# A change to a kernel

A Trainium2 kernel in raw Bass. Each change is traced through the code before it is run; then its result is given, and at the end why.

## The inputs

From the reference program:

~~~python
kernel_name = 'mk_lm_tower_d1_tok_ids256_r4_1c4cf9'
~~~

The reference program's inputs, by name, type and shape:

~~~text
x: int32 [8, 256]
L0_tok_byte_embed: float32 [64, 32]
L0_tok_channel_embed: float32 [4, 32]
L0_tok_start_token: float32 [32]
L0_tok_in_w: float32 [64, 32]
L0_tok_in_b: float32 [64]
L0_tok_conv_w: float32 [6, 64, 64, 3]
L0_tok_conv_b: float32 [6, 64]
L0_tok_pw_w: float32 [6, 64, 64]
L0_tok_pw_b: float32 [6, 64]
L0_tok_out1_w: float32 [64, 64]
L0_tok_out1_b: float32 [64]
L0_tok_out2_w: float32 [64, 64]
L0_tok_out2_b: float32 [64]
L0_attn_Q: float32 [8, 64, 64]
L0_attn_E: float32 [8, 64, 64]
L0_ffn_ln1_w: float32 [64]
L0_ffn_ln2_w: float32 [64]
L0_ffn_wq: float32 [64, 64]
L0_ffn_wk: float32 [32, 64]
L0_ffn_wv: float32 [32, 64]
L0_ffn_wo: float32 [64, 64]
L0_ffn_router_w: float32 [8, 64]
L0_ffn_w1: float32 [8, 170, 64]
L0_ffn_w2: float32 [8, 64, 170]
L0_ffn_w3: float32 [8, 170, 64]
~~~

## The kernel

This version passes the check below. Parts that the changes do not touch are left out, as marked.

~~~python
import concourse.bass as bass
from concourse import mybir
from contextlib import ExitStack
import numpy as np
B, T, C, V, EMB = 8, 256, 64, 64, 32
LAYERS, TAPS, PAD = 6, 3, 64
HEADS = 8
NH, NKV, HD = 4, 2, 16
NE, HID, MAIN = 8, 170, 128
REM = HID - MAIN
PAIRS, TILES, P = 4, 16, 128
CH = NE + NE // 2
NEG = -1e30
ATT_SCALE, FFN_SCALE, HH_SCALE = 64.0, 16.0, 4.0
def tower(nc, x, tcn_w, tcn_b, out2_b, emb, in_b, attn_q, attn_e, qkv_w, wo_t, ln1, ln2, router,
          w1m, w1r, w3m, w3r, w2m, w2r, cos_t, sin_t, out):
    f32, f16, bf16, i32 = mybir.dt.float32, mybir.dt.float16, mybir.dt.bfloat16, mybir.dt.int32
    ALU = mybir.AluOpType
    ACT = mybir.ActivationFunctionType
    AX = mybir.AxisListType.X
    NBLK = 3 * LAYERS + LAYERS + 2
    ctx = ExitStack()
    with ctx:
        def sb(name, shape, dt=f32):
            return ctx.enter_context(nc.sbuf_tensor(name, shape, dt))
        def sem(name):
            return ctx.enter_context(nc.semaphore(name))
        bank = [ctx.enter_context(nc.psum_tensor(f"bank{i}", [P, 512], f32)) for i in range(8)]
        NW, NX = NBLK * P, 4 * (PAD + T)
# ... lines 30 to 54 left out
        L = sb("L", [P, TILES, V])
# ... lines 56 to 60 left out
        s2 = sb("s2", [P, 2, 4, 2, V])
        shl = sb("shl", [P, 2, 4, 4, V], f16)
# ... lines 63 to 65 left out
        sTs = sb("sTs", [P, TILES, P], f16)
# ... lines 67 to 71 left out
        RING = 6
# ... lines 73 to 84 left out
        NWO = NH * C + NH
# ... lines 86 to 118 left out
        ge = sqr[:, 0, :, :].rearrange("p a (i j) -> p a i j", j=NE)
        gt = sqr[:, 1, :, :].rearrange("p a (i j) -> p a i j", j=NE)
        lowidx = sb("lowidx", [P, NE, NE])
        gate = sb("gate", [P, TILES, NE])
        sil = qT[:, :, 3, :]
        moe = qst[:, :, :, :, :, :].rearrange("p a b c d e -> p (a b c d e)")[:, 0:4 * 2 * NE * C].bitcast(f32) \
            .rearrange("p (a e c) -> p a e c", a=4, e=NE)
        fin = L
        names = ["ld_tok", "ld_emb", "ld_tcn0", "ld_tcn1", "ld_attn", "ld_ffn", "ld_w1", "ld_w3", "ld_w2", "stored",
                 "gchain", "consts", "memz", "bd_zero", "vchain", "embc_ready", "table_ps", "table_ready",
                 "onehot_ready", "emb_ps", "x_ready", "conv_ps", "hid_ready", "out_gelu", "pw_ps", "pw_gelu", "out1_ps",
                 "logits_ps", "logits_read", "lsub_ready", "exp_ready", "lsum_ready", "ln_ready", "var_ready", "rstd_ready",
                 "s_ready", "shl_ready", "h_ready", "tr32_ps", "tr16_ps", "sTs_ready", "twice_ready", "bdT_ready", "bdS_ready",
                 "M_ps", "M_ready", "q_ps", "q_ready", "om_ps", "om_ready", "o_ps", "o_ready", "o_high", "o_low", "e_ps", "h2_ready",
                 "var2_ready", "rstd2_ready", "q1_ready", "rinv_ready", "hr_ready", "hsplit_ready", "trh_ps", "hTs_ready",
                 "qkv_ps", "rope_ready", "parts2_ready", "v_ready", "split_ready", "stk_ps", "stk_ready", "p1_ps", "max_ready",
                 "nms_ready", "nmT_ps", "nmT_ready", "p2_ps", "exp2_ready", "y_ps", "y_ready", "yT_ps", "yT_ready",
                 "wo_ps", "x2_ready", "ym_ready", "ss_ready", "r2_ready", "fs_ready", "fsplit_ready", "trf_ps", "fTs_ready",
                 "rt_ps", "rexp_in", "rexp_ready", "gate_ready", "a_ps", "b_ps", "sil_ready", "hh_ready", "w2_ps",
                 "mix_ready", "fin_ready", "wts_ready", "w1cast", "w2_scaled", "w2_cast", "hx_ready", "hi_ready", "lo_ready", "wt_zero_low", "wt_zero_high"]
        S = {n: sem(n) for n in names}
        QKV_BANK = (5, 5, 2, 0)
        STACK_B = {(0, 0): 6, (0, 1): 7, (2, 1): 8, (2, 2): 9, (3, 0): 10, (3, 1): 11, (4, 1): 12, (4, 2): 13,
                   (5, 0): 14, (5, 1): 15}
        GATE_STEPS = ((6, 7, 8), (12, 13, 14), (36, 37, 38), (39, 46, 47))
        def stack_bank(g):
            return g % 2 if g < 6 else 1
        block = ctx.enter_context(nc.Block())
        def xrows(half):
            return x[4 * half:4 * half + 4, 0:T - 1]
# ... lines 149 to 202 left out
        def _(pool):
            n = [0]
            def link(ins):
                n[0] += 1
                ins.then_inc(S["gchain"], 1)
                pool.wait_ge(S["gchain"], n[0])
            made = [0]
            def const(ins):
                made[0] += 1
                ins.then_inc(S["consts"], 1)
                pool.wait_ge(S["consts"], made[0])
# ... lines 214 to 255 left out
            def split(dst, src, ready):
                link(nc.gpsimd.tensor_copy(dst[:, :, 0, :], src))
                nc.gpsimd.tensor_tensor(dst[:, :, 1, :], src, dst[:, :, 0, :], ALU.subtract).then_inc(S[ready], 1)
            def inverse_root(dst, src, p, before, ready):
                g4 = slice(4 * p, 4 * p + 4)
                pool.wait_ge(S[before], p + 1)
                nc.gpsimd.tensor_tensor(stat[:, dst, g4], stat[:, src, g4], neghalf[:, 0:4], ALU.pow) \
                    .then_inc(S[ready], 1)
            def variance_root(p):
                inverse_root(4, 3, p, "var_ready", "rstd_ready")
            def first_split(p):
                pool.wait_ge(S["s_ready"], p + 1)
                if p >= 2:
                    pool.wait_ge(S["M_ps"], p - 1)
                split(shl[:, p % 2, :, 1:3, :], s2[:, p % 2, :, 0, :], "shl_ready")
            def first_h(p):
                g4 = slice(4 * p, 4 * p + 4)
                pool.wait_ge(S["ln_ready"], 1)
                nc.gpsimd.tensor_tensor(h[:, g4, :], L[:, g4, :], stat[:, 1, g4].unsqueeze(2)
                                        .to_broadcast([P, 4, V]), ALU.subtract).then_inc(S["h_ready"], 1)
            def variance2_root(p):
                inverse_root(12, 11, p, "var2_ready", "rstd2_ready")
            def square2_root(p):
                inverse_root(6, 5, p, "q1_ready", "rinv_ready")
            def second_split(p):
                pool.wait_ge(S["hr_ready"], p + 1)
                if p:
                    pool.wait_ge(S["trh_ps"], p)
                split(shlB[:, :, :, :], hrB[:, :, :], "hsplit_ready")
            def third_root(p):
                inverse_root(8, 7, p, "ss_ready", "r2_ready")
            def third_split(p):
                pool.wait_ge(S["fs_ready"], p + 1)
                if p >= 2:
                    pool.wait_ge(S["trf_ps"], p - 1)
                split(shl[:, p % 2, :, 1:3, :], s2[:, p % 2, :, 0, :], "fsplit_ready")
            def head_sum(b):
                pool.wait_ge(S["ym_ready"], 2 * b + 2)
                m = ym[:, b % 2, :, :, :]
                link(nc.gpsimd.tensor_tensor(m[:, :, 0:2, :], m[:, :, 0:2, :], m[:, :, 2:4, :], ALU.add))
                link(nc.gpsimd.tensor_tensor(m[:, :, 0, :], m[:, :, 0, :], m[:, :, 1, :], ALU.add))
                nc.gpsimd.tensor_tensor(x2[:, 2 * b:2 * b + 2, :], m[:, :, 0, :], xf[:, 2 * b:2 * b + 2, :],
                                        ALU.add).then_inc(S["x2_ready"], 1)
                pool.wait_ge(S["x2_ready"], b + 1)
            def both_rows(p):
                g4 = slice(4 * p, 4 * p + 4)
                nc.gpsimd.tensor_tensor(hx[:, g4, :], h[:, g4, :], x2[:, g4, :], ALU.add).then_inc(S["hx_ready"], 1)
                pool.wait_ge(S["hx_ready"], p + 1)
            def low_part(u):
                v, i = u // 3, u % 3
                pool.wait_ge(S["hi_ready"], u + 1)
                if v >= 3:
                    pool.wait_ge(S["w2_ps"], 4 * (v - 2))
                nc.gpsimd.tensor_tensor(hhx[:, v % 3, 1, i, :], hh[:, u % RING, :], hhx[:, v % 3, 0, i, :],
                                        ALU.subtract).then_inc(S["lo_ready"], 1)
                pool.wait_ge(S["lo_ready"], u + 1)
            pool.wait_ge(S["w2_scaled"], 2)
            for i, (dst, src) in enumerate(((w2h, w2s), (w2xh, w2x))):
                link(nc.gpsimd.tensor_copy(dst[:, 0, :, :], src))
                nc.gpsimd.tensor_tensor(dst[:, 1, :, :], src, dst[:, 0, :, :], ALU.subtract).then_inc(S["w2_cast"], 1)
                pool.wait_ge(S["w2_cast"], i + 1)
            variance_root(0)
            first_split(0)
            variance_root(1)
            def pair_parts(p):
                pool.wait_ge(S["rope_ready"], 1)
                pool.wait_ge(S["stk_ps"], 4 * (p - 1))
                r6 = rope[:, :, :].rearrange("p a (n e) -> p a n e", e=HD)
                t6 = rot[:, :, :].rearrange("p a (n e) -> p a n e", e=HD)
                d_ = qst[:, p % 2, :, :, :, :]
                q_, k_ = slice(0, 4), slice(4, 6)
                link(nc.gpsimd.tensor_copy(d_[:, :, :, 0, :], r6))
                link(nc.gpsimd.tensor_tensor(t6, r6, d_[:, :, :, 0, :], ALU.subtract))
                link(nc.gpsimd.tensor_copy(d_[:, :, q_, 3, :], t6[:, :, q_, :]))
                link(nc.gpsimd.tensor_copy(d_[:, :, k_, 1, :], t6[:, :, k_, :]))
                link(nc.gpsimd.tensor_tensor(d_[:, :, q_, 5, :], t6[:, :, q_, :], d_[:, :, q_, 3, :], ALU.subtract))
                link(nc.gpsimd.tensor_tensor(d_[:, :, k_, 2, :], t6[:, :, k_, :], d_[:, :, k_, 1, :], ALU.subtract))
                for i, (heads, dst, src) in enumerate(((q_, 1, 0), (q_, 2, 0), (q_, 4, 3), (k_, 3, 0), (k_, 5, 0),
                                                       (k_, 4, 1))):
                    nc.gpsimd.tensor_copy(d_[:, :, heads, dst, :], d_[:, :, heads, src, :]) \
                        .then_inc(S["parts2_ready"], 1)
                    pool.wait_ge(S["parts2_ready"], i + 1)
            def low_rows(g):
                pool.wait_ge(S["o_high"], g + 1)
                nc.gpsimd.tensor_tensor(oTx[:, g % 2, 1, :, :], oT[:, g % 2, :, :], oTx[:, g % 2, 0, :, :],
                                        ALU.subtract).then_inc(S["o_low"], 1)
                pool.wait_ge(S["o_low"], g + 1)
            for g in range(TILES):
# ... lines 344 to 346 left out
                if s == 0 and p + 1 < PAIRS:
                    first_split(p + 1)
                if g == 4:
                    first_h(0)
# ... lines 351 to 383 left out
        def _(act):
            def conv_gelu(l, p):
                act.wait_ge(S["conv_ps"], PAIRS * l + p + 1)
                if l:
                    act.wait_ge(S["pw_ps"], PAIRS * (l - 1) + p + 1)
                nc.scalar.activation(hid1[:, p, :], bank[p][:, 0:T], ACT.Gelu,
                                     bias=bt[:, l:l + 1]).then_inc(S["hid_ready"], 1)
            def pw_gelu(l, p):
                act.wait_ge(S["pw_ps"], PAIRS * l + p + 1)
                if l:
                    act.wait_ge(S["x_ready"], PAIRS * l + p + 1)
                nc.scalar.activation(hid2[:, p, :], bank[4 + p][:, 0:T], ACT.Gelu,
                                     bias=bt[:, LAYERS + l:LAYERS + l + 1]).then_inc(S["pw_gelu"], 1)
            def out_gelu(p):
                act.wait_ge(S["out1_ps"], p + 1)
                nc.scalar.activation(hid1[:, p, :], bank[p][:, 0:T], ACT.Gelu,
                                     bias=bt[:, 2 * LAYERS:2 * LAYERS + 1]).then_inc(S["out_gelu"], 1)
            act.wait_ge(S["ld_tcn0"], 64)
            for l in range(LAYERS - 1):
# ... lines 403 to 419 left out
            def exponentials(p):
                act.wait_ge(S["lsub_ready"], p + 1)
                if p >= 2:
                    act.wait_ge(S["lsum_ready"], p - 1)
                nc.scalar.activation(ex[:, p % 2, :, :], L[:, 4 * p:4 * p + 4, :], ACT.Exp) \
                    .then_inc(S["exp_ready"], 1)
            def chunk_rows(p):
                act.wait_ge(S["s_ready"], p + 1)
                act.wait_ge(S["consts"], 9)
                for src in range(2):
                    for dst in range(2):
                        sq = slice(64 * src, 64 * src + 64)
                        dq = slice(64 * dst, 64 * dst + 64)
                        o = bdS[dq, 8 * p:8 * p + 8, dq].rearrange("p (a cc) i -> p a cc i", cc=2)[:, :, src, :]
                        r = nc.scalar.copy(o, s2[sq, p % 2, :, dst, :])
                r.then_inc(S["bdS_ready"], 1)
            def rows_twice(p):
                act.wait_ge(S["shl_ready"], p + 1)
                nc.scalar.copy(shl[:, p % 2, :, 0:4:3, :], shl[:, p % 2, :, 1:3, :]) \
                    .then_inc(S["twice_ready"], 1)
            def turned_rows(p):
                act.wait_ge(S["tr32_ps"], p + 1)
                for hf in range(2):
                    q = slice(64 * hf, 64 * hf + 64)
                    r = nc.scalar.copy(bdT[q, 8 * p:8 * p + 8, q], bank[0][q, :].rearrange("p (a u) -> p a u", u=64))
                r.then_inc(S["bdT_ready"], 1)
                act.wait_ge(S["tr16_ps"], p + 1)
                nc.scalar.copy(sTs[:, 4 * p:4 * p + 4, :].rearrange("p a b -> p (a b)"),
                               bank[1][:, 0:256].bitcast(f16)).then_inc(S["sTs_ready"], 1)
            def outer_out(p):
                act.wait_ge(S["M_ps"], p + 1)
                for hf in range(2):
                    q = slice(64 * hf, 64 * hf + 64)
                    r = nc.scalar.copy(bdM[q, 2 * p:2 * p + 2, :, q],
                                       bank[1][q, 0:384].rearrange("p (b k j) -> p b k j", b=2, k=3))
                r.then_inc(S["M_ready"], 1)
            def q_out(p, a):
                act.wait_ge(S["q_ps"], 4 * p + a + 1)
                if p >= 2:
                    act.wait_ge(S["o_ps"], 4 * (p - 1))
                nc.scalar.mul(qT[:, p % 2, a, :], bank[2 + a % 2][:, :], 1.0 / ATT_SCALE).then_inc(S["q_ready"], 1)
            def o_out(g):
                act.wait_ge(S["o_ps"], g + 1)
                if g >= 2:
                    act.wait_ge(S["o_low"], g - 1)
                nc.scalar.mul(oT[:, g % 2, :, :].rearrange("p a (cc t) -> p cc a t", cc=2),
                              bank[6][:, :].rearrange("p (cc a t) -> p cc a t", cc=2, a=4), 1.0 / ATT_SCALE) \
                    .then_inc(S["o_ready"], 1)
                act.wait_ge(S["o_ready"], g + 1)
                if g >= 2:
                    act.wait_ge(S["e_ps"], g - 1)
                nc.scalar.copy(oTx[:, g % 2, 0, :, :], oT[:, g % 2, :, :]).then_inc(S["o_high"], 1)
            def h_rows(p):
                act.wait_ge(S["trh_ps"], p + 1)
                nc.scalar.copy(hTs[:, 4 * p:4 * p + 4, :].rearrange("p a b -> p (a b)"),
                               bank[QKV_BANK[p]][:, 0:256].bitcast(f16)).then_inc(S["hTs_ready"], 1)
            def stacked(g):
                act.wait_ge(S["stk_ps"], g + 1)
                nc.scalar.copy(qkT[:, g, :, :].rearrange("p a b -> p (a b)"),
                               bank[stack_bank(g)][0:96, 0:384].bitcast(bf16)).then_inc(S["stk_ready"], 1)
            chunk_rows(0)
            turned_rows(0)
            rows_twice(0)
            outer_out(0)
            for a in range(4):
                q_out(0, a)
            exponentials(0)
            exponentials(1)
            for g in range(TILES):
                p, s = g // 4, g % 4
                if s == 3 and p + 1 < PAIRS:
                    q_out(p + 1, 3)
                o_out(g)
                if g == 2:
                    exponentials(2)
                    exponentials(3)
                if g == 3:
                    act.wait_ge(S["lsum_ready"], PAIRS)
                    nc.scalar.activation(stat[:, 1, :], stat[:, 0, :], ACT.Ln).then_inc(S["ln_ready"], 1)
                if s == 0 and p + 1 < PAIRS:
                    chunk_rows(p + 1)
                if s == 0 and p >= 2:
                    h_rows(p - 2)
                if s == 1 and p + 1 < PAIRS:
                    rows_twice(p + 1)
                    turned_rows(p + 1)
                if s == 2 and p + 1 < PAIRS:
                    outer_out(p + 1)
                    for a in range(3):
                        q_out(p + 1, a)
                if p == PAIRS - 1:
                    stacked(s)
            def probs(b, u):
                act.wait_ge(S["p2_ps"], 3 * b + u + 1)
                if b >= 2:
                    act.wait_ge(S["y_ps"], b - 1)
                nc.scalar.activation(pT[:, b % 2, u, :], bank[5 + (3 * b + u) % 2][:, :],
                                     ACT.Exp).then_inc(S["exp2_ready"], 1)
            def y_rows(b):
                act.wait_ge(S["y_ps"], b + 1)
                if b >= 2:
                    act.wait_ge(S["wo_ps"], 2 * b - 2)
                nc.scalar.copy(yT[:, b % 2, :], bank[7][:, 0:T]).then_inc(S["yT_ready"], 1)
            def f_rows(p, b_):
                act.wait_ge(S["trf_ps"], p + 1)
                nc.scalar.copy(fTs[:, 4 * p:4 * p + 4, :].rearrange("p a b -> p (a b)"),
                               bank[b_][:, 0:256].bitcast(f16)).then_inc(S["fTs_ready"], 1)
            def router_exp(p):
                act.wait_ge(S["rexp_in"], p + 1)
                nc.scalar.activation(lg[:, p, :, :], lg[:, p, :, :], ACT.Exp).then_inc(S["rexp_ready"], 1)
# ... lines 530 to 550 left out
            def high_part(u):
                v, i = u // 3, u % 3
                act.wait_ge(S["hh_ready"], u + 1)
                if v >= 3:
                    act.wait_ge(S["w2_ps"], 4 * (v - 2))
                nc.scalar.copy(hhx[:, v % 3, 0, i, :], hh[:, u % RING, :]).then_inc(S["hi_ready"], 1)
# ... lines 557 to 576 left out
        def _(dve):
            n = [0]
            def link(ins):
                n[0] += 1
                ins.then_inc(S["vchain"], 1)
                dve.wait_ge(S["vchain"], n[0])
            V_ = nc.vector
# ... lines 584 to 604 left out
            for p in range(PAIRS):
                dve.wait_ge(S["emb_ps"], p + 1)
                V_.tensor_copy(Xp[:, p, PAD + 1:PAD + T], bank[p][:, 1:T]).then_inc(S["x_ready"], 1)
            def residual(l, p):
                dve.wait_ge(S["pw_gelu"], PAIRS * l + p + 1)
                dve.wait_ge(S["conv_ps"], PAIRS * l + p + 1)
                V_.tensor_tensor(Xp[:, p, PAD:PAD + T], Xp[:, p, PAD:PAD + T], hid2[:, p, :], ALU.add) \
                    .then_inc(S["x_ready"], 1)
            def split16(hi, lo, src, scale, scratch):
                link(V_.tensor_scalar(scratch, src, scale, None, ALU.mult))
                link(V_.tensor_copy(hi, scratch))
                link(V_.tensor_tensor(lo, scratch, hi, ALU.subtract))
            def weights_setup(stage):
# ... lines 618 to 631 left out
                elif stage in (2, 3):
                    dve.wait_ge(S["ld_w1" if stage == 2 else "ld_w3"], 64)
                    dst = w1h if stage == 2 else w3h
                    link(V_.tensor_scalar(w1s[:, :, :], w1s[:, :, :], lns[:, 1:2], FFN_SCALE, ALU.mult, ALU.mult))
# ... lines 636 to 647 left out
            def bc4(ap):
                return ap.unsqueeze(2).to_broadcast([P, 4, V])
            def logits_out(p):
                g4 = slice(4 * p, 4 * p + 4)
                dve.wait_ge(S["logits_ps"], p + 1)
                (V_.tensor_tensor(L[:, g4, :].rearrange("p (hf tt) v -> p tt hf v", hf=2),
                                      bank[4 + p][:, 0:256].rearrange("p (tt hf v) -> p tt hf v", tt=2, hf=2),
                                      b2bc[:, :].unsqueeze(1).unsqueeze(1).to_broadcast([P, 2, 2, V]), ALU.add)
                 .then_inc(S["logits_read"], 1))
            def ln0_a(p):
                g4 = slice(4 * p, 4 * p + 4)
                dve.wait_ge(S["logits_read"], p + 1)
                link(V_.tensor_reduce(stat[:, 2, g4], L[:, g4, :], AX, ALU.max))
                V_.tensor_tensor(L[:, g4, :], L[:, g4, :], bc4(stat[:, 2, g4]), ALU.subtract) \
                    .then_inc(S["lsub_ready"], 1)
                dve.wait_ge(S["lsub_ready"], p + 1)
            def centre(p, src, c_, q_, at, ready):
                g4 = slice(4 * p, 4 * p + 4)
                link(V_.tensor_reduce(stat[:, 2, g4], src, AX, ALU.add))
                link(V_.scalar_tensor_tensor(c_, bc4(stat[:, 2, g4]), -1.0 / V, src, ALU.mult, ALU.add))
                link(V_.tensor_tensor(q_, c_, c_, ALU.mult))
                link(V_.tensor_reduce(stat[:, 9, g4], q_, AX, ALU.add))
                V_.tensor_scalar(stat[:, at, g4], stat[:, 9, g4], 1.0 / V, 1e-5, ALU.mult, ALU.add) \
                    .then_inc(S[ready], 1)
            def ln0_b(p):
                centre(p, L[:, 4 * p:4 * p + 4, :], cen[:, p % 2], sqr[:, p % 2], 3, "var_ready")
            def exp_sum(p):
                dve.wait_ge(S["exp_ready"], p + 1)
                V_.tensor_reduce(stat[:, 0, 4 * p:4 * p + 4], ex[:, p % 2, :, :], AX, ALU.add) \
                    .then_inc(S["lsum_ready"], 1)
            def ln0_c(p):
                g4 = slice(4 * p, 4 * p + 4)
                dve.wait_ge(S["rstd_ready"], p + 1)
                if p >= 2:
                    dve.wait_ge(S["shl_ready"], p - 1)
                    dve.wait_ge(S["M_ps"], p - 1)
                    dve.wait_ge(S["bdS_ready"], p - 1)
                V_.tensor_tensor(s2[:, p % 2, :, :, :], cen[:, p % 2, :, :].unsqueeze(2).to_broadcast([P, 4, 2, V]),
                                 stat[:, 4, g4].unsqueeze(2).unsqueeze(2).to_broadcast([P, 4, 2, V]), ALU.mult) \
                    .then_inc(S["s_ready"], 1)
            def mask_omega(g):
                dve.wait_ge(S["om_ps"], g + 1)
                if g >= 2:
                    dve.wait_ge(S["o_ps"], g - 1)
                V_.tensor_tensor(om[:, g % 2, :].rearrange("p (a t) -> p a t", t=64),
                                 bank[4][:, :].rearrange("p (a t) -> p a t", t=64),
                                 trimul[:, :].unsqueeze(1).to_broadcast([P, 8, 64]), ALU.mult) \
                    .then_inc(S["om_ready"], 1)
            def ln2_a(p):
                g4 = slice(4 * p, 4 * p + 4)
                dve.wait_ge(S["e_ps"], 4 * p + 4)
                dve.wait_ge(S["h_ready"], p + 1)
                V_.tensor_tensor(h[:, g4, :], h[:, g4, :], bank[7][:, 0:256].rearrange("p (a c) -> p a c", a=4),
                                 ALU.add).then_inc(S["h2_ready"], 1)
                dve.wait_ge(S["h2_ready"], p + 1)
            def ln2_b(p):
                if p:
                    dve.wait_ge(S["hr_ready"], p)
                centre(p, h[:, 4 * p:4 * p + 4, :], cenB[:, :, :], sqrB[:, :, :], 11, "var2_ready")
            def ln2_c(p):
                g4 = slice(4 * p, 4 * p + 4)
                dve.wait_ge(S["rstd2_ready"], p + 1)
                link(V_.tensor_tensor(xf[:, g4, :], cenB[:, :, :], bc4(stat[:, 12, g4]), ALU.mult))
                link(V_.tensor_tensor(stat[:, 10, g4], stat[:, 12, g4], stat[:, 12, g4], ALU.mult))
                link(V_.tensor_tensor(stat[:, 10, g4], stat[:, 10, g4], stat[:, 9, g4], ALU.mult))
                V_.tensor_scalar(stat[:, 5, g4], stat[:, 10, g4], 1.0 / V, 1e-6, ALU.mult, ALU.add) \
                    .then_inc(S["q1_ready"], 1)
            def ln2_d(p):
                g4 = slice(4 * p, 4 * p + 4)
                dve.wait_ge(S["rinv_ready"], p + 1)
                if p:
                    dve.wait_ge(S["hsplit_ready"], p)
                V_.tensor_tensor(hrB[:, :, :], xf[:, g4, :], bc4(stat[:, 6, g4]), ALU.mult) \
                    .then_inc(S["hr_ready"], 1)
# ... lines 722 to 729 left out
                    def half(ap, k):
                        return ap.rearrange("p a (n two e) -> p a n two e", two=2, e=8)[:, :, :, k, :]
# ... lines 732 to 741 left out
            def exact_parts(p):
                if p >= 2:
                    dve.wait_ge(S["stk_ps"], 4 * (p - 1))
                r6 = rope[:, :, :].rearrange("p a (n e) -> p a n e", e=HD)
                t6 = rot[:, :, :].rearrange("p a (n e) -> p a n e", e=HD)
                d_ = qst[:, p % 2, :, :, :, :]
                link(V_.tensor_copy(d_[:, :, :, 0, :], r6))
                link(V_.tensor_tensor(t6, r6, d_[:, :, :, 0, :], ALU.subtract))
                link(V_.tensor_copy(d_[:, :, 0:4, 3, :], t6[:, :, 0:4, :]))
                link(V_.tensor_copy(d_[:, :, 4:6, 1, :], t6[:, :, 4:6, :]))
            def exact_parts_end(p):
                t6 = rot[:, :, :].rearrange("p a (n e) -> p a n e", e=HD)
                d_ = qst[:, p % 2, :, :, :, :]
                V_.tensor_tensor(d_[:, :, 0:4, 5, :], t6[:, :, 0:4, :], d_[:, :, 0:4, 3, :], ALU.subtract)
                V_.tensor_tensor(d_[:, :, 4:6, 2, :], t6[:, :, 4:6, :], d_[:, :, 4:6, 1, :], ALU.subtract)
                V_.tensor_copy(d_[:, :, 0:4, 1, :], d_[:, :, 0:4, 0, :])
                V_.tensor_copy(d_[:, :, 0:4, 2, :], d_[:, :, 0:4, 0, :])
                V_.tensor_copy(d_[:, :, 0:4, 4, :], d_[:, :, 0:4, 3, :])
                V_.tensor_copy(d_[:, :, 4:6, 3, :], d_[:, :, 4:6, 0, :])
                V_.tensor_copy(d_[:, :, 4:6, 5, :], d_[:, :, 4:6, 0, :])
                n_split = min(p, 2) + 1
                V_.tensor_copy(d_[:, :, 4:6, 4, :], d_[:, :, 4:6, 1, :]).then_inc(S["split_ready"], 1)
                dve.wait_ge(S["split_ready"], n_split)
            dve.wait_ge(S["ld_tcn1"], 48)
            residual(LAYERS - 1, 0)
            residual(LAYERS - 1, 1)
            residual(LAYERS - 1, 2)
            logits_out(0)
            ln0_a(0)
            residual(LAYERS - 1, 3)
            ln0_b(0)
            logits_out(1)
            ln0_c(0)
            logits_out(2)
            logits_out(3)
            ln0_a(1)
            ln0_b(1)
            ln0_a(2)
            ln0_a(3)
            dve.wait_ge(S["consts"], 6)
            for g in range(TILES):
                p, s = g // 4, g % 4
                mask_omega(g)
                if g == 0:
                    exp_sum(0)
                    exp_sum(1)
# ... lines 788 to 808 left out
            def row_max(b):
                for u in range(3):
                    dve.wait_ge(S["p1_ps"], 3 * b + u + 1)
                    g, h0, nh = (2 * b, 0, 4) if u == 0 else (2 * b + 1, 2 * (u - 1), 2)
                    V_.tensor_reduce(nmx[:, g, h0:h0 + nh],
                                     bank[3 + (3 * b + u) % 2][:, :].rearrange("p (n s) -> p n s", n=nh),
                                     AX, ALU.max, negate=True).then_inc(S["max_ready"], 1)
                dve.wait_ge(S["max_ready"], 3 * b + 3)
                src, d_, r_ = nmx[:, 2 * b:2 * b + 2, :], nms[:, b % 2, :, :, :], nmr[:, b % 2, :, :]
# ... lines 818 to 821 left out
                link(V_.tensor_copy(d_[:, :, :, 1], r_))
                V_.tensor_tensor(d_[:, :, :, 2], r_, d_[:, :, :, 1], ALU.subtract).then_inc(S["nms_ready"], 1)
            def max_out(b):
                dve.wait_ge(S["nmT_ps"], b + 1)
                if b >= 2:
                    dve.wait_ge(S["p2_ps"], 3 * b - 3)
                V_.tensor_copy(nmT[:, b % 2, :, :].rearrange("p a b -> p (a b)"),
                               bank[0][0:3 * NH, 0:P].bitcast(bf16)).then_inc(S["nmT_ready"], 1)
            def share(g):
                b = g // 2
                dve.wait_ge(S["wo_ps"], g + 1)
                if b >= 2:
                    dve.wait_ge(S["x2_ready"], b - 1)
                link(V_.reciprocal(rec[:, g, :], bank[2][:, NH * C:NWO]))
                V_.tensor_tensor(ym[:, b % 2, g % 2, :, :], bank[2][:, 0:NH * C].rearrange("p (n c) -> p n c", n=NH),
                                 rec[:, g, :].unsqueeze(2).to_broadcast([P, NH, C]), ALU.mult) \
                    .then_inc(S["ym_ready"], 1)
            def rms_square(p):
                g4 = slice(4 * p, 4 * p + 4)
                dve.wait_ge(S["x2_ready"], 2 * p + 2)
                link(V_.tensor_tensor(sqr[:, p % 2, :, :], x2[:, g4, :], x2[:, g4, :], ALU.mult))
                link(V_.tensor_reduce(stat[:, 10, g4], sqr[:, p % 2, :, :], AX, ALU.add))
                V_.tensor_scalar(stat[:, 7, g4], stat[:, 10, g4], 1.0 / C, 1e-6, ALU.mult, ALU.add) \
                    .then_inc(S["ss_ready"], 1)
            def rms_rows(p):
                g4 = slice(4 * p, 4 * p + 4)
                dve.wait_ge(S["r2_ready"], p + 1)
                if p >= 2:
                    dve.wait_ge(S["fsplit_ready"], p - 1)
                V_.tensor_tensor(s2[:, p % 2, :, 0, :], x2[:, g4, :], bc4(stat[:, 8, g4]), ALU.mult) \
                    .then_inc(S["fs_ready"], 1)
            def b8(ap):
                return ap.unsqueeze(2).to_broadcast([P, 4, NE])
            def router_in(p):
                g4 = slice(4 * p, 4 * p + 4)
                dve.wait_ge(S["rt_ps"], p + 1)
                l_ = lg[:, p, :, :]
                ps = bank[(1, 1, 7, 4)[p]][:, 0:4 * NE].rearrange("p (a e) -> p a e", a=4)
                link(V_.tensor_reduce(stat[:, 10, g4], ps, AX, ALU.max))
                link(V_.tensor_tensor(l_, ps, b8(stat[:, 10, g4]), ALU.subtract))
                V_.tensor_scalar(l_, l_, 1.0 / FFN_SCALE, None, ALU.mult).then_inc(S["rexp_in"], 1)
            def ranks(p):
                dve.wait_ge(S["rexp_ready"], p + 1)
                l_ = lg[:, p, :, :]
                e_i = l_.unsqueeze(3).to_broadcast([P, 4, NE, NE])
                e_j = l_.unsqueeze(2).to_broadcast([P, 4, NE, NE])
                low = lowidx[:, :, :].unsqueeze(1).to_broadcast([P, 4, NE, NE])
                link(V_.tensor_tensor(gt[:, :, :, :], e_j, e_i, ALU.is_gt))
                link(V_.tensor_tensor(ge[:, :, :, :], e_j, e_i, ALU.is_ge))
                link(V_.tensor_tensor(ge[:, :, :, :], ge[:, :, :, :], low, ALU.mult))
            def ranks_end(p):
                g4 = slice(4 * p, 4 * p + 4)
                link(V_.tensor_tensor(ge[:, :, :, :], ge[:, :, :, :], gt[:, :, :, :], ALU.max))
                link(V_.tensor_reduce(gate[:, g4, :], ge[:, :, :, :], AX, ALU.add))
            def gates(p):
                g4 = slice(4 * p, 4 * p + 4)
                l_ = lg[:, p, :, :]
                link(V_.scalar_tensor_tensor(gate[:, g4, :], gate[:, g4, :], 1.5, l_, ALU.is_lt, ALU.mult))
                link(V_.tensor_reduce(stat[:, 10, g4], l_, AX, ALU.add))
                link(V_.tensor_reduce(stat[:, 9, g4], gate[:, g4, :], AX, ALU.add))
                link(V_.scalar_tensor_tensor(stat[:, 9, g4], stat[:, 10, g4], 1e-9, stat[:, 9, g4], ALU.mult, ALU.add))
                link(V_.reciprocal(stat[:, 10, g4], stat[:, 9, g4]))
                V_.scalar_tensor_tensor(gate[:, g4, :], gate[:, g4, :], 1.0 / (HH_SCALE * FFN_SCALE),
                                        b8(stat[:, 10, g4]), ALU.mult, ALU.mult) \
                    .then_inc(S["gate_ready"], 1)
                dve.wait_ge(S["gate_ready"], p + 1)
# ... lines 888 to 919 left out
            def mix(g):
                dve.wait_ge(S["w2_ps"], 16 * (g // 4) + 12 + g % 4 + 1)
                V_.tensor_tensor(moe[:, g % 4, :, :], bank[4 + g % 4][:, :].rearrange("p (e c) -> p e c", e=NE),
                                 gate[:, g, :].unsqueeze(2).to_broadcast([P, NE, C]), ALU.mult) \
                    .then_inc(S["mix_ready"], 1)
            def reduce_rows(g):
                dve.wait_ge(S["mix_ready"], g + 1)
                dve.wait_ge(S["hx_ready"], PAIRS)
                link(V_.tensor_reduce(fin[:, g, :], moe[:, g % 4, :, :].rearrange("p e c -> p c e"), AX, ALU.add))
                V_.tensor_tensor(fin[:, g, :], fin[:, g, :], hx[:, g, :], ALU.add).then_inc(S["fin_ready"], 1)
# ... lines 930 to 962 left out
        def _(pe):
            def mm(out_, l_, r_, a, z, skip=False):
                return nc.tensor.matmul(out_, l_, r_, start=a, stop=z, skip_group_check=skip)
# ... lines 966 to 973 left out
            def conv(l, p):
                pe.wait_ge(S["x_ready"], PAIRS * l + p + 1)
                if l:
                    pe.wait_ge(S["hid_ready"], PAIRS * (l - 1) + p + 1)
                for k in range(TAPS):
                    at = PAD - (TAPS - 1 - k) * 2 ** l
                    r = mm(bank[p][:, 0:T], Wt[:, (TAPS + 1) * l + k, :], Xp[:, p, at:at + T], k == 0, k == TAPS - 1)
                r.then_inc(S["conv_ps"], 1)
            def pointwise(l, p):
                pe.wait_ge(S["hid_ready"], PAIRS * l + p + 1)
                if l:
                    pe.wait_ge(S["pw_gelu"], PAIRS * (l - 1) + p + 1)
                mm(bank[4 + p][:, 0:T], Wt[:, (TAPS + 1) * l + TAPS, :], hid1[:, p, :], True, True) \
                    .then_inc(S["pw_ps"], 1)
            def out1(p):
                pe.wait_ge(S["x_ready"], PAIRS * LAYERS + p + 1)
                mm(bank[p][:, 0:T], Wt[:, NBLK - 2, :], Xp[:, p, PAD:PAD + T], True, True) \
                    .then_inc(S["out1_ps"], 1)
            def logits(p):
                pe.wait_ge(S["out_gelu"], p + 1)
                for tt in range(2):
                    r = mm(bank[4 + p][:, P * tt:P * tt + P], hid1[:, p, P * tt:P * tt + P], Wt[:, NBLK - 1, :],
                           True, True)
                r.then_inc(S["logits_ps"], 1)
            for l in range(LAYERS - 1):
# ... lines 999 to 1006 left out
                for p in range(PAIRS):
                    pointwise(l, p)
            l = LAYERS - 1
            conv(l, 0)
            conv(l, 1)
# ... lines 1012 to 1025 left out
            def prep(p):
                pe.wait_ge(S["s_ready"], p + 1)
                pe.wait_ge(S["consts"], 3)
                if p == 0:
                    pe.wait_ge(S["out_gelu"], 2)
                else:
                    pe.wait_ge(S["bdT_ready"], p)
                    pe.wait_ge(S["M_ready"], p)
                for a in range(4):
                    r = nc.tensor.transpose(bank[0][:, P * a:P * a + P],
                                            s2[:, p % 2, a, :, :].rearrange("p a b -> p (a b)"), identf[:, :])
                r.then_inc(S["tr32_ps"], 1)
                pe.wait_ge(S["shl_ready"], p + 1)
                for a in range(4):
                    r = nc.tensor.transpose(bank[1][:, 64 * a:64 * a + 64].bitcast(f16),
                                            shl[:, p % 2, a, 1:3, :].rearrange("p a b -> p (a b)"), ident16[:, :])
                r.then_inc(S["tr16_ps"], 1)
            def outer_sums(p):
                pe.wait_ge(S["sTs_ready"], p + 1)
                pe.wait_ge(S["twice_ready"], p + 1)
                for hf in range(2):
                    for k in range(3):
                        o = bank[1][:, 64 * (3 * hf + k):64 * (3 * hf + k) + 64]
                        parts = [(2 * hf, 64 if k == 0 else P)] + ([(2 * hf + 1, 64)] if k == 2 else [])
                        prods = [(a, rows, x_, w_) for a, rows in parts for x_, w_ in ((0, 0), (0, 1), (1, 0))]
                        for i, (a, rows, x_, w_) in enumerate(prods):
                            r = mm(o, shl[0:rows, p % 2, a, 2 * x_:2 * x_ + 2, :].rearrange("p a b -> p (a b)"),
                                   shl[0:rows, p % 2, a, 1 + w_, :], i == 0, i == len(prods) - 1)
                r.then_inc(S["M_ps"], 1)
            def query(p, a):
                if p == 0 and a == 0:
                    pe.wait_ge(S["wts_ready"], 1)
                    pe.wait_ge(S["out_gelu"], PAIRS)
                if 4 * p + a >= 2:
                    pe.wait_ge(S["q_ready"], 4 * p + a - 1)
                rhs = sTs[:, 4 * p:4 * p + 4, :].rearrange("p a b -> p (a b)")
                for w in range(2):
                    r = mm(bank[2 + a % 2][:, :], qwh[:, w, a, :], rhs, w == 0, w == 1)
                r.then_inc(S["q_ps"], 1)
            def omega(g):
                p = g // 4
                pe.wait_ge(S["q_ready"], 4 * p + 4)
                pe.wait_ge(S["bdT_ready"], p + 1)
                if g == 0:
                    pe.wait_ge(S["logits_read"], 1)
                if g >= 1:
                    pe.wait_ge(S["om_ready"], g)
                for cc in range(2):
                    t0 = P * (g % 4) + 64 * cc
                    r = mm(bank[4][:, 256 * cc:256 * cc + 256].rearrange("p (a t) -> p a t", a=4),
                           bdT[:, 2 * g + cc, :], qT[:, p % 2, :, t0:t0 + 64], True, True)
                r.then_inc(S["om_ps"], 1)
            def attend(g):
                p = g // 4
                pe.wait_ge(S["om_ready"], g + 1)
                pe.wait_ge(S["bdS_ready"], p + 1)
                pe.wait_ge(S["M_ready"], p + 1)
                if g == 0:
                    pe.wait_ge(S["logits_read"], 3)
                if g >= 1:
                    pe.wait_ge(S["o_ready"], g)
                for cc in range(2):
                    k = 2 * (g % 2) + cc
                    o = bank[6][:, 256 * cc:256 * cc + 256]
                    t0 = P * (g % 4) + 64 * cc
                    r = mm(o, bdS[:, 2 * g + cc, :], om[:, g % 2, 256 * cc:256 * cc + 256], True, k == 0)
                    if k:
                        r = mm(o.rearrange("p (a t) -> p a t", a=4), bdM[:, g // 2, k - 1, :],
                               qT[:, p % 2, :, t0:t0 + 64], False, True)
                r.then_inc(S["o_ps"], 1)
            def project(g):
                pe.wait_ge(S["o_low"], g + 1)
                if g == 0:
                    pe.wait_ge(S["logits_read"], 4)
                if g % 4 == 0 and g:
                    pe.wait_ge(S["h2_ready"], g // 4)
                for a in range(4):
                    for n, (x_, w_) in enumerate(((0, 0), (0, 1), (1, 0))):
                        r = mm(bank[7][:, 64 * (g % 4):64 * (g % 4) + 64], oTx[:, g % 2, x_, a, :], ewx[:, w_, a, :],
                               a == 0 and n == 0, a == 3 and n == 2)
                r.then_inc(S["e_ps"], 1)
            def rows(p):
                pe.wait_ge(S["hsplit_ready"], p + 1)
                before = (("logits_read", 2), ("v_ready", 1), ("q_ready", TILES), ("nmT_ready", 4))[p]
                pe.wait_ge(S[before[0]], before[1])
                b_ = bank[QKV_BANK[p]]
                for a in range(4):
                    r = nc.tensor.transpose(b_[:, 64 * a:64 * a + 64].bitcast(f16),
                                            shlB[:, a, :, :].rearrange("p a b -> p (a b)"), ident16[:, :])
                r.then_inc(S["trh_ps"], 1)
            def qkv(p):
                pe.wait_ge(S["hTs_ready"], p + 1)
                if p == 0:
                    pe.wait_ge(S["w1cast"], 1)
                for a in range(4):
                    for w in range(2):
                        r = mm(bank[QKV_BANK[p]][:, P * a:P * a + P], hTs[:, 4 * p + a, :], qkvh[:, w, :], w == 0, w == 1)
                r.then_inc(S["qkv_ps"], 1)
            def stack(g):
# ... lines 1125 to 1129 left out
                if g < 2:
                    pe.wait_ge(S[("bdT_ready", "M_ready")[g]], PAIRS)
                else:
                    pe.wait_ge(S["stk_ready"], g - 1 if g < 6 else g)
                for n_ in range(6):
                    r = nc.tensor.transpose(bank[stack_bank(g)][0:96, 64 * n_:64 * n_ + 64].bitcast(bf16),
# ... lines 1136 to 1138 left out
            def scores_for_max(b, u):
                pe.wait_ge(S["stk_ready"], 2 * b + (1 if u == 0 else 2))
                U = 3 * b + u
                if U == 0:
# ... lines 1143 to 1161 left out
            def max_rows(b):
                pe.wait_ge(S["nms_ready"], b + 1)
                if b:
                    pe.wait_ge(S["nmT_ready"], b)
                if b == 0:
                    pe.wait_ge(S["stk_ready"], 5)
                if b == 4:
                    pe.wait_ge(S["v_ready"], PAIRS)
                for a in range(2):
                    r = nc.tensor.transpose(bank[0][0:3 * NH, 64 * a:64 * a + 64].bitcast(bf16),
                                            nms[:, b % 2, a, :, :].rearrange("p a b -> p (a b)"), identb[:, :])
                r.then_inc(S["nmT_ps"], 1)
            def scores_shifted(b, u):
                pe.wait_ge(S["nmT_ready"], b + 1)
                U = 3 * b + u
# ... lines 1177 to 1212 left out
            def out_rows(b, a):
                pe.wait_ge(S["yT_ready"], b + 1)
                g = 2 * b + a
                if g:
                    pe.wait_ge(S["ym_ready"], g)
                else:
                    pe.wait_ge(S["v_ready"], 3)
                    pe.wait_ge(S["ld_ffn"], 16 * 16)
                mm(bank[2][:, 0:NWO], yT[:, b % 2, P * a:P * a + P], wo_sb[:, :], True, True) \
                    .then_inc(S["wo_ps"], 1)
            def f_transposed(p, b_):
# ... lines 1224 to 1228 left out
                elif p == 2:
                    pe.wait_ge(S["exp2_ready"], 3 * B)
                else:
                    pe.wait_ge(S["mix_ready"], 1)
                for a in range(4):
                    r = nc.tensor.transpose(bank[b_][:, 64 * a:64 * a + 64].bitcast(f16),
                                            shl[:, p % 2, a, 1:3, :].rearrange("p a b -> p (a b)"), ident16[:, :])
                r.then_inc(S["trf_ps"], 1)
            def routed(p, b_):
                pe.wait_ge(S["fTs_ready"], p + 1)
                if p == 2:
                    pe.wait_ge(S["yT_ready"], B)
                if p == 3:
                    pe.wait_ge(S["mix_ready"], 5)
                for a in range(4):
                    for w in range(2):
                        r = mm(bank[b_][:, NE * a:NE * a + NE], fTs[:, 4 * p + a, :], rwh[:, w, :], w == 0, w == 1)
                r.then_inc(S["rt_ps"], 1)
            prep(0)
            outer_sums(0)
            for a in range(4):
                query(0, a)
            omega(0)
            pe.wait_ge(S["ld_attn"], 48)
            for g in range(TILES):
                p, s = g // 4, g % 4
                if s == 0 and p >= 2:
                    rows(p - 2)
                if s == 3 and p + 1 < PAIRS:
                    query(p + 1, 3)
                    attend(g)
                    omega(g + 1)
                else:
                    if g + 1 < TILES:
                        omega(g + 1)
                    attend(g)
                if s == 2 and p + 1 < PAIRS:
                    outer_sums(p + 1)
                    query(p + 1, 0)
                if g:
                    project(g - 1)
                if s == 1 and p + 1 < PAIRS:
                    prep(p + 1)
                if s == 2 and p + 1 < PAIRS:
                    query(p + 1, 1)
                    query(p + 1, 2)
                if s == 1 and p >= 2:
                    qkv(p - 2)
                if p == PAIRS - 1:
                    stack(s)
            scores_for_max(0, 0)
# ... lines 1280 to 1286 left out
            def stack_at(b, place):
                if (b, place) in STACK_B:
                    stack(STACK_B[b, place])
# ... lines 1290 to 1322 left out
            def down(n_, k, t_):
# ... lines 1324 to 1327 left out
                if v == 0 and t_ >= 2:
                    pe.wait_ge(S["fTs_ready"] if t_ == 2 else S["rexp_in"], 3)
                if n_ and k == 0:
                    pe.wait_ge(S["mix_ready"], 4 * (n_ - 1) + t_ + 1)
                if t_ == 0 and n_ in (1, 2) and k == 0:
                    pe.wait_ge(S["fTs_ready"] if n_ == 1 else S["rexp_in"], PAIRS)
                o = bank[4 + t_]
                c = slice(P * t_, P * t_ + P)
# ... lines 1336 to 1344 left out
            for n_ in range(PAIRS):
                rhs = fTs[:, 4 * n_:4 * n_ + 4, :].rearrange("p a b -> p (a b)")
                pe.wait_ge(S["fTs_ready"], n_ + 1)
                for k in range(NE // 2):
                    for i in range(3):
# ... lines 1350 to 1352 left out
                        for w_, b0, read, done in ((w1h, 0, "sil_ready", "a_ps"), (w3h, 2, "hh_ready", "b_ps")):
                            if u == 0:
                                pe.wait_ge(S["nmT_ready" if b0 == 0 else "ym_ready"], B if b0 == 0 else TILES)
                                pe.wait_ge(S["w1cast"], 2)
                            if u == 1:
                                pe.wait_ge(S["rexp_in" if b0 == 0 else "max_ready"], 2 if b0 == 0 else 3 * B)
                            if u >= 2:
                                pe.wait_ge(S[read], u - 1)
# ... lines 1361 to 1377 left out
def kernel(**inputs):
# ... lines 1379 to 1384 left out
    def cat(*xs):
        return _np.concatenate(xs, axis=1)
# ... lines 1387 to 1397 left out
    cos_t = (_np.tile(_np.cos(ang), (1, NH + NKV)) * scale).astype(_np.float32)
    sin_t = (_np.tile(_np.sin(ang) * sign, (1, NH + NKV)) * scale).astype(_np.float32)
# ... lines 1400 to 1414 left out
    for name, v in arrs.items():
        v = _np.ascontiguousarray(v)
        arrays[f"in_{name}_dram"] = v
        args.append(nc.dram_tensor(f"in_{name}_dram", v.shape, _mybir.dt.from_np(v.dtype), kind="ExternalInput").ap())
    args.append(nc.dram_tensor("out_0_dram", (B, T, C), _mybir.dt.float32, kind="ExternalOutput").ap())
# ... lines 1420 to 1423 left out
~~~

## The check

Each version is built for the chip and then run in the instruction-level simulator with its race detector on. The run must end, and the outputs must be finite and agree with the reference within bounds. A version can fail by a data race, a semaphore race, a deadlock, NaN or inf, wrong values, a read of memory that it has not written, or a refusal by the build. The simulator fills memory that was never written with NaN and refuses most reads of bytes that still belong to an earlier tile.

## Change 1, to the kernel above

~~~diff
--- before.py
+++ after.py
@@ -128,7 +128,7 @@
                  "gchain", "consts", "memz", "bd_zero", "vchain", "embc_ready", "table_ps", "table_ready",
                  "onehot_ready", "emb_ps", "x_ready", "conv_ps", "hid_ready", "out_gelu", "pw_ps", "pw_gelu", "out1_ps",
                  "logits_ps", "logits_read", "lsub_ready", "exp_ready", "lsum_ready", "ln_ready", "var_ready", "rstd_ready",
-                 "s_ready", "shl_ready", "h_ready", "tr32_ps", "tr16_ps", "sTs_ready", "twice_ready", "bdT_ready", "bdS_ready",
+                 "s_ready", "shl0_ready", "shl_ready", "h_ready", "tr32_ps", "tr16_ps", "sTs_ready", "twice_ready", "bdT_ready", "bdS_ready",
                  "M_ps", "M_ready", "q_ps", "q_ready", "om_ps", "om_ready", "o_ps", "o_ready", "o_high", "o_low", "e_ps", "h2_ready",
                  "var2_ready", "rstd2_ready", "q1_ready", "rinv_ready", "hr_ready", "hsplit_ready", "trh_ps", "hTs_ready",
                  "qkv_ps", "rope_ready", "parts2_ready", "v_ready", "split_ready", "stk_ps", "stk_ready", "p1_ps", "max_ready",
@@ -315,7 +315,6 @@
                 nc.gpsimd.tensor_tensor(dst[:, 1, :, :], src, dst[:, 0, :, :], ALU.subtract).then_inc(S["w2_cast"], 1)
                 pool.wait_ge(S["w2_cast"], i + 1)
             variance_root(0)
-            first_split(0)
             variance_root(1)
             def pair_parts(p):
                 pool.wait_ge(S["rope_ready"], 1)
@@ -434,7 +433,7 @@
                         r = nc.scalar.copy(o, s2[sq, p % 2, :, dst, :])
                 r.then_inc(S["bdS_ready"], 1)
             def rows_twice(p):
-                act.wait_ge(S["shl_ready"], p + 1)
+                act.wait_ge(S["shl_ready" if p else "shl0_ready"], max(p, 1))
                 nc.scalar.copy(shl[:, p % 2, :, 0:4:3, :], shl[:, p % 2, :, 1:3, :]) \
                     .then_inc(S["twice_ready"], 1)
             def turned_rows(p):
@@ -480,9 +479,11 @@
             chunk_rows(0)
             turned_rows(0)
             rows_twice(0)
+            q_out(0, 0)
+            q_out(0, 1)
             outer_out(0)
-            for a in range(4):
-                q_out(0, a)
+            q_out(0, 2)
+            q_out(0, 3)
             exponentials(0)
             exponentials(1)
             for g in range(TILES):
@@ -504,8 +505,9 @@
                     rows_twice(p + 1)
                     turned_rows(p + 1)
                 if s == 2 and p + 1 < PAIRS:
+                    q_out(p + 1, 0)
                     outer_out(p + 1)
-                    for a in range(3):
+                    for a in range(1, 3):
                         q_out(p + 1, a)
                 if p == PAIRS - 1:
                     stacked(s)
@@ -679,7 +681,7 @@
                 g4 = slice(4 * p, 4 * p + 4)
                 dve.wait_ge(S["rstd_ready"], p + 1)
                 if p >= 2:
-                    dve.wait_ge(S["shl_ready"], p - 1)
+                    dve.wait_ge(S["shl_ready"], max(p - 2, 1))
                     dve.wait_ge(S["M_ps"], p - 1)
                     dve.wait_ge(S["bdS_ready"], p - 1)
                 V_.tensor_tensor(s2[:, p % 2, :, :, :], cen[:, p % 2, :, :].unsqueeze(2).to_broadcast([P, 4, 2, V]),
@@ -767,11 +769,16 @@
             residual(LAYERS - 1, 1)
             residual(LAYERS - 1, 2)
             logits_out(0)
+            dve.wait_ge(S["logits_read"], 1)
+            ln0_b(0)
+            residual(LAYERS - 1, 3)
             ln0_a(0)
-            residual(LAYERS - 1, 3)
-            ln0_b(0)
             logits_out(1)
             ln0_c(0)
+            dve.wait_ge(S["s_ready"], 1)
+            link(V_.tensor_copy(shl[:, 0, :, 1, :], s2[:, 0, :, 0, :]))
+            V_.tensor_tensor(shl[:, 0, :, 2, :], s2[:, 0, :, 0, :], shl[:, 0, :, 1, :], ALU.subtract) \
+                .then_inc(S["shl0_ready"], 1)
             logits_out(2)
             logits_out(3)
             ln0_a(1)
@@ -1035,7 +1042,7 @@
                     r = nc.tensor.transpose(bank[0][:, P * a:P * a + P],
                                             s2[:, p % 2, a, :, :].rearrange("p a b -> p (a b)"), identf[:, :])
                 r.then_inc(S["tr32_ps"], 1)
-                pe.wait_ge(S["shl_ready"], p + 1)
+                pe.wait_ge(S["shl_ready" if p else "shl0_ready"], max(p, 1))
                 for a in range(4):
                     r = nc.tensor.transpose(bank[1][:, 64 * a:64 * a + 64].bitcast(f16),
                                             shl[:, p % 2, a, 1:3, :].rearrange("p a b -> p (a b)"), ident16[:, :])
@@ -1245,9 +1252,11 @@
                         r = mm(bank[b_][:, NE * a:NE * a + NE], fTs[:, 4 * p + a, :], rwh[:, w, :], w == 0, w == 1)
                 r.then_inc(S["rt_ps"], 1)
             prep(0)
+            query(0, 0)
+            query(0, 1)
             outer_sums(0)
-            for a in range(4):
-                query(0, a)
+            query(0, 2)
+            query(0, 3)
             omega(0)
             pe.wait_ge(S["ld_attn"], 48)
             for g in range(TILES):
@@ -1263,8 +1272,8 @@
                         omega(g + 1)
                     attend(g)
                 if s == 2 and p + 1 < PAIRS:
+                    query(p + 1, 0)
                     outer_sums(p + 1)
-                    query(p + 1, 0)
                 if g:
                     project(g - 1)
                 if s == 1 and p + 1 < PAIRS:
~~~

### Trace

1. The hunks, in the diff's order.
 - `names` gains `shl0_ready`.
 - Pool loses `first_split(0)`, one `shl_ready` increment and one link.
 - `rows_twice` waits on `shl0_ready` for p = 0, else on `shl_ready` at p.
 - ACT startup runs `q_out(0, 0)` and `q_out(0, 1)` before `outer_out(0)`; in the loop `q_out(p + 1, 0)` moves ahead of `outer_out(p + 1)`.
 - `ln0_c` waits for `shl_ready` at `max(p - 2, 1)`.
 - DVE runs `ln0_b(0)` before `residual(.., 3)` and `ln0_a(0)`, and writes `shl[:, 0, :, 1:3, :]` itself.
 - `prep` gets the same wait swap as `rows_twice`.
 - PE runs `query(0, 0)` and `query(0, 1)` ahead of `outer_sums(0)`; in the loop `query(p + 1, 0)` moves ahead of `outer_sums(p + 1)`. These touch `sTs` and banks 1, 2 and 3.

2. New semaphore. The list holds well over a hundred names, and the Trainium skill (its overview page) gives 256 per NeuronCore. One more fits on the printed count. The DVE subtraction is its only printed incrementer, so it reaches 1 and both waits ask for 1.

3. Does the renumbered `shl_ready` still match? Pool now increments it only in `first_split(1)`, `(2)`, `(3)`, giving 1, 2, 3. `rows_twice(1)` and `prep(1)` ask for 1, those of p = 3 ask for 3. The counts match. Pool calls `first_split(p + 1)` at s == 0, so p = 1 comes at g = 0 as before. The gchain count comes from `n[0]`, so dropping a link shifts both sides together.

4. `ln0_c(2)` overwrites `s2[:, 0]`. Its former Pool reader is gone; the reader is now DVE's own subtraction. The wait `M_ps` at 1 follows `outer_sums(0)`, which waited `twice_ready` 1, which followed `shl0_ready`. That orders the read. `ln0_c(3)` overwrites `s2[:, 1]`, read by `first_split(1)`, which is `shl_ready` 1, and `max(1, 1)` is 1. For p = 2 the wait of 1 needs `ln0_c(1)`, which is earlier, so no cycle appears.

5. DVE reorder. `ln0_b(0)` reads `L[:, 0:4]` after the added wait `logits_read` 1. It centres unshifted logits; subtracting a row constant changes neither the centred rows nor the variance except by rounding. `stat[:, 2]` is written by the sum, read by the linked `scalar_tensor_tensor`, and only then rewritten with the maximum in `ln0_a(0)`. `L` is changed after both linked reads. `exponentials(0)` still waits on `lsub_ready`. No stale statistic is found here. Whether `cen` or `sqr` share storage with the tower is in left-out lines.

6. The DVE split. After `ln0_c(0)` DVE waits `s_ready` 1, copies `s2[:, 0, :, 0, :]` of shape [128, 4, 64] into fp16 lane 1, links, then subtracts into lane 2. Shapes agree, all operands are SBUF tensors starting at partition 0, and the link covers the read-after-write that the Trainium skill's Vector page says the DRAIN does not. `first_split(2)` later overwrites these lanes after `M_ps` 1, which covers both PE readers and the ACT copy. This place holds.

7. ACT against PE order for the queries. PE issues query 0, query 1, outer, query 2, query 3; ACT drains q 0, q 1, outer, q 2, q 3. `query(0, 2)` waits `q_ready` 1, supplied by `q_out(0, 0)` without needing `outer_out(0)`. In the loop PE issues query 0 then outer, and ACT mirrors this. No circular wait results. The queries reuse each other's banks 2 and 3 only behind `q_ready`.

8. What orders the moved queries behind the data they read? `query` takes `rhs = sTs[:, 4 * p:4 * p + 4, :]`. That buffer is written on ACT by `turned_rows(p)`: `act.wait_ge(S["tr16_ps"], p + 1)`, then the copy from bank 1 with `.then_inc(S["sTs_ready"], 1)`. The only printed wait on it is in `outer_sums`: `pe.wait_ge(S["sTs_ready"], p + 1)`. The body of `query` is fully printed and waits for `wts_ready`, `out_gelu` and `q_ready` only. Before the change every query came after the `outer_sums` of its pair and inherited its wait.

9. First trip. PE runs `prep(0)`, which ends in the increment of `tr16_ps`, then `query(0, 0)`. Its waits are `wts_ready` 1 and `out_gelu` 4, with no `q_ready` wait because 4p + a is 0. `out_gelu` comes from ACT work before `turned_rows(0)`. The incrementer of `wts_ready` is left out, so for p = 0 a hidden order cannot be excluded from it. `query(0, 1)` has index 1 and also waits for nothing more.

10. Loop trip g = 2, p = 0, s = 2: this does not depend on `wts_ready`. At g = 1 PE issues `prep(1)`. At g = 2 it issues `omega(3)` (`q_ready` 4, `bdT_ready` 1, `om_ready` 2), `attend(2)` (`om_ready` 3, `bdS_ready` 1, `M_ready` 1, `o_ready` 2), then `query(1, 0)` with `q_ready` 3. On ACT `o_ready` 2 is reached inside `o_out(1)`, and `turned_rows(1)` is issued after `o_out(1)` in the s == 1 branch. So none of these values shows that the write to `sTs[:, 4:8]` is done. `om_ready` 3 comes from DVE after `om_ps` 3 and `o_ps` 1; the printed part of that chain does not include `sTs_ready` 2 either.

11. Last such trip, g = 10, p = 2: `query(3, 0)` waits `q_ready` 11, while `attend(10)` needs `o_ready` 10 from `o_out(9)`, again ahead of `turned_rows(3)` on ACT. The gap repeats for `sTs[:, 12:16]`. `outer_sums(p + 1)` carries the needed wait but now comes one call too late.

12. Weighing. The DVE and Pool renumbering is consistent and no cycle was found. The moved queries read `sTs` on PE with nothing ordering them after the ACT copy. Each `sTs` slot is written once, so an early read would also see unwritten NaN bytes; yet the defect is an unordered read and write pair, which the race detector reports whatever the timing. The forecast is a data race on `sTs`, with an unwritten read or NaN as the lesser alternatives.

Verdict before the run: it fails with a data race (chance of passing: 4 in 100).

### Result

The version read memory that it had not written, or went out of bounds.

~~~text
RuntimeError: Attempt to read data for sbuf tensor sTs (id: 37) accessed memory that's uninitialized
~~~

## Trying a fix

Steps 8 to 11 found this fault: the message's uninitialized `sTs` is the `rhs` of the moved queries, read before the copy in `turned_rows`. A repair can supply `sTs_ready` at `p + 1` before each pair's first query; placed inside `query`, it mends both moved places.

~~~diff
--- before.py
+++ after.py
@@ -1061,4 +1061,6 @@
                 r.then_inc(S["M_ps"], 1)
             def query(p, a):
+                if a == 0:
+                    pe.wait_ge(S["sTs_ready"], p + 1)
                 if p == 0 and a == 0:
                     pe.wait_ge(S["wts_ready"], 1)
~~~

The wait puts every query of a pair behind the ACT copy, since queries 1 to 3 follow query 0 on PE. `turned_rows(p)` needs only transposes from `prep(p)` and earlier ACT work, none of it behind the waiting query, so no cycle appears. The count p + 1 equals the increments by then. What remains is a fault hidden so far, likely in storage shared by `cen` or `sqr` or in left-out setup; that risk looks small. Chance of passing: 90 in 100.

The patched version passed the check.

The pass confirms that `query` lacked an order behind the ACT copy into `sTs`, and that the rest of change 1 holds in the simulator; the patched version was not run on a chip. The patch cures the fault, keeps the moved queries and gives up only the unsafe overlap with the copy. The wait could also stand before `query(0, 0)` and before `query(p + 1, 0)` at the call sites.

## Why change 1 failed

The deciding rule, from the Trainium skill's overview, is that engines run in parallel and synchronize only through semaphores. Before the change, `outer_sums(p)` preceded every query of its pair, so PE's in-order stream carried its `sTs_ready` wait to them.

On a chip. An early matmul would use leftover `sTs` data; that was not run.

The trace in hindsight. Steps 8 to 11 found the real cause. Step 12 then chose the wrong report: "the defect is an unordered read and write pair, which the race detector reports whatever the timing". Nothing printed says that the detector speaks before the check on unwritten bytes. The same step held the contrary fact, "Each `sTs` slot is written once".

The printed order pointed to the unwritten read. On PE, `query(0, 0)` directly follows the `tr16_ps` transposes. On ACT, the `sTs` copy still has to wait for `tr16_ps`. If the other two waits are already met, the read comes first and finds bytes with no writer yet. The hidden place of the `wts_ready` increment left this likely, not certain.

Step 10 also has a wrong number. `omega(3)` waits for `om_ready` 3, not 2, because the line is `pe.wait_ge(S["om_ready"], g)`. Its conclusion stands, since `attend(2)` was already listed with `om_ready` 3.

To carry over. When a call moves ahead of another on the same engine, list the waits it inherited from that call, and check that each buffer it reads or writes is still ordered, by a wait of its own or by an earlier one on that engine. If the unprotected buffer is written only once and its writer follows closely, weigh an unwritten read above a race report.
